# A change to a kernel

A Trainium2 kernel in Tile for eight cores. Each change is traced through the code before it is run; then its result is given, and at the end why.

## The inputs

From the reference program:

~~~python
kernel_name = 'mk_seq_postln_d1_jaxref_r4_91a93c'
~~~

The reference program's inputs, by name, type and shape, before any split over the cores:

~~~text
L0_attn_x: bfloat16 [16, 512, 256]
L0_attn_Wq: bfloat16 [256, 256]
L0_attn_Wk: bfloat16 [256, 256]
L0_attn_Wv: bfloat16 [256, 256]
L0_attn_gq: bfloat16 [16]
L0_attn_gk: bfloat16 [16]
L0_attn_Wo: bfloat16 [256, 256]
L0_attn_bo: bfloat16 [256]
L0_attn_ln_w: bfloat16 [256]
L0_attn_ln_b: bfloat16 [256]
L0_ffn_ln_gamma: bfloat16 [256]
L0_ffn_ln_beta: bfloat16 [256]
L0_ffn_mu: bfloat16 [256, 16, 16]
L0_ffn_scale: bfloat16 [1]
L0_ffn_w1: bfloat16 [16, 256, 64]
L0_ffn_b1: bfloat16 [16, 64]
L0_ffn_w2: bfloat16 [16, 64, 256]
L0_ffn_b2: bfloat16 [16, 256]
~~~

## The kernel

This version passes the check below. Parts that the changes do not touch are left out, as marked.

~~~python
import contextlib
import numpy as np
import ml_dtypes
from concourse import mybir, bass
from concourse.libnrt import get_dma_mask_from_physical, PhysicalAddress, logical_to_physical_core_id
A = mybir.ActivationFunctionType
O = mybir.AluOpType
X = mybir.AxisListType.X
BF = mybir.dt.bfloat16
F32 = mybir.dt.float32
THRESH = 0.29514
SHARP = 15.0
EPS = 1e-5
def input_shard_spec():
    return {"L0_attn_x": (("core_a", "core_b", "hbm"), None, None)}
T_HI = float(np.float32(THRESH).astype(ml_dtypes.bfloat16))
T_LO = THRESH - T_HI
def _consts():
    p = np.arange(128)
    a = np.zeros((128, 262), np.float32)
    a[:, 0:128] = np.eye(128)
    a[:, 128:256] = (p[:, None] // 16 == p[None, :] // 16)
# ... lines 23 to 36 left out
class Counted:
    def __init__(self, eng):
        self.eng, self.cols = eng, 0
    def matmul(self, out, lhsT, rhs, **kw):
        self.cols += int(np.prod(rhs.shape[1:]))
        return self.eng.matmul(out, lhsT=lhsT, rhs=rhs, **kw)
    def transpose(self, out, in_, ident):
        self.cols += 128
        return self.eng.transpose(out, in_, ident)
def kernel(tc, ins, outs):
    nc = tc.nc
    I = {k.replace("L0_", ""): v for k, v in ins.items()}
    out = outs[0]
    x = I["attn_x"]
    V, S, G = nc.vector, nc.scalar, nc.gpsimd
    T = Counted(nc.tensor)
    ET_ = mybir.EngineType
    with contextlib.ExitStack() as es:
        cp = es.enter_context(tc.tile_pool(name="const", bufs=1))
        wk = es.enter_context(tc.tile_pool(name="work", bufs=2))
        ps = es.enter_context(tc.tile_pool(name="psum", bufs=1, space=bass.MemoryType.PSUM))
        es.enter_context(tc.manual_schedule(engines={ET_.Activation, ET_.PE, ET_.DVE, ET_.Pool}))
        banks = {"sc": [ps.tile([128, 1024], F32, name=f"sc{i}") for i in range(2)],
                 "av": [ps.tile([128, 512], F32, name=f"av{i}") for i in range(2)],
                 "mi": [ps.tile([128, 512], F32, name=f"mi{i}") for i in range(2)]}
        turn = {k: 0 for k in banks}
        def psum(kind, shape, dt):
            t = banks[kind][turn[kind] % 2]
            turn[kind] += 1
            n = int(np.prod(shape[1:]))
            ap = t[:] if dt == F32 else t[:].bitcast(dt)
            ap = ap[0:shape[0], 0:n]
            if len(shape) == 3:
                ap = ap.rearrange("p (a b) -> p a b", a=shape[1])
            elif len(shape) == 4:
                ap = ap.rearrange("p (a b c) -> p a b c", a=shape[1], b=shape[2])
            return ap
        def misc(shape, dt=F32):
            return psum("mi", shape, dt)
        def avt(shape, dt=F32):
            return psum("av", shape, dt)
        def big(shape, dt=F32):
            return psum("sc", shape, dt)
        ca, cb = _consts()
        ctab = nc.inline_tensor(ca)
        ctab2 = nc.inline_tensor(cb)
        xt = [cp.tile([128, 4, 256], BF, name=f"x{b}") for b in range(2)]
        xTt = [cp.tile([128, 2, 512], BF, name=f"xT{b}") for b in range(2)]
        xr = [x[b].rearrange("(c p) d -> p c d", p=128) for b in range(2)]
        ct = cp.tile([128, 262], BF, name="ct")
        cu = cp.tile([128, 768], BF, name="cu")
        wqk = cp.tile([128, 2, 512], BF, name="wqk")
        wv = cp.tile([128, 2, 256], BF, name="wv")
        wo = cp.tile([128, 2, 256], BF, name="wo")
        cols = cp.tile([128, 4], BF, name="cols")
        g16 = cp.tile([16, 2], BF, name="g16")
        nc.sync.dma_start(out=xt[0][:, 0:2, :], in_=xr[0][:, 0:2, :])
        S.dma_start(out=ct[:], in_=ctab[:, :])
        nc.sync.dma_start(out=wqk[:, :, 0:256], in_=I["attn_Wq"].rearrange("(k p) n -> p k n", p=128))
        S.dma_start(out=wqk[:, :, 256:512], in_=I["attn_Wk"].rearrange("(k p) n -> p k n", p=128))
# ... lines 97 to 112 left out
        rows = cp.tile([128, 3, 256], BF, name="rows")
        for i, k in enumerate(("attn_bo", "ffn_ln_gamma", "ffn_ln_beta")):
            nc.sync.dma_start(out=rows[:, i, :], in_=I[k].rearrange("(o d) -> o d", o=1).to_broadcast([128, 256]))
        scl = cp.tile([128, 1], BF, name="scl")
        nc.sync.dma_start(out=scl[:], in_=I["ffn_scale"].rearrange("(o d) -> o d", o=1).to_broadcast([128, 1]))
        mu = cp.tile([128, 2, 256], BF, name="mu")
        nc.sync.dma_start(out=mu[:], in_=I["ffn_mu"].rearrange("(k p) e s -> p k (e s)", p=128))
        w1 = cp.tile([128, 2, 16, 64], BF, name="w1")
        for k in range(2):
            nc.sync.dma_start(out=w1[:, k], in_=I["ffn_w1"].rearrange("e (k p) h -> k p e h", p=128)[k])
        w2 = cp.tile([128, 8, 256], BF, name="w2")
        nc.sync.dma_start(out=w2[:], in_=I["ffn_w2"].rearrange("(q two) h d -> (two h) q d", two=2))
        b1 = cp.tile([8, 128], BF, name="b1")
        nc.sync.dma_start(out=b1[:], in_=I["ffn_b1"].rearrange("(q two) h -> q (two h)", two=2))
        b2 = cp.tile([16, 256], BF, name="b2")
        nc.sync.dma_start(out=b2[:], in_=I["ffn_b2"][:, :])
        ztab = nc.inline_tensor(np.zeros((128, 1024), ml_dtypes.bfloat16))
        every = [cp.tile([128, 7, 1024], BF, name=f"every{b}") for b in range(2)]
# ... lines 131 to 135 left out
        warm = cp.tile([128, 512], BF, name="warm")
        V.memset(warm[:].bitcast(U32), 0)
        ident = ct[:, 0:128]
# ... lines 139 to 141 left out
        epst = cp.tile([128, 1], F32, name="epst")
        V.memset(epst[:], EPS)
        ones = cp.tile([128, 128], BF, name="ones")
        V.memset(ones[:], 1.0)
        mk = cp.tile([128, 6], F32, name="mk")
        V.tensor_copy(mk[:], ct[:, 256:262])
        colf = cp.tile([128, 4], F32, name="colf")
        mhalf = cp.tile([128, 8], F32, name="mhalf")
        G.memset(mhalf[:], -0.5)
        onesf = cp.tile([128, 128], F32, name="onesf")
        G.memset(onesf[:], 1.0)
        vpad, hbd = [], []
        for b in range(2):
            vp = cp.tile([128, 4, 2, 256], BF, name=f"vpad{b}")
            G.memset(vp[:].bitcast(U32), 0)
            vpad.append(vp)
        for b in range(2):
            h_ = cp.tile([128, 8, 32], BF, name=f"hbd{b}")
            G.memset(h_[:].bitcast(U32), 0)
            hbd.append(h_)
        qT = [[cp.tile([128, 2, 512], BF, name=f"qT{b}{p}") for p in range(2)] for b in range(2)]
        kT = [[cp.tile([128, 2, 512], BF, name=f"kT{b}{p}") for p in range(2)] for b in range(2)]
        gs = [cp.tile([128, 2, 512], BF, name=f"gs{b}") for b in range(2)]
        xb = [cp.tile([128, 4, 256], F32, name=f"xb{b}") for b in range(2)]
        gqm = [cp.tile([128, 128], BF, name=f"gqm{p}") for p in range(2)]
        gkm = [cp.tile([128, 8], BF, name=f"gkm{p}") for p in range(2)]
        mus = cp.tile([128, 2, 256], BF, name="mus")
        wvp = cp.tile([128, 2, 256], BF, name="wvp")
# ... lines 170 to 173 left out
        sclf = cp.tile([128, 1], F32, name="sclf")
        st = [dict() for _ in range(2)]
        def newton(dst, src, n, pool=False):
            y = dst
            t = wk.tile([128, n], F32, name=f"nt{n}")
            V.tensor_scalar(y.bitcast(I32), src.bitcast(I32), 1, None, O.arith_shift_right)
            V.tensor_scalar(y.bitcast(I32), y.bitcast(I32), -1, 0x5F3759DF, O.mult, O.add)
            for _ in range(2):
                if pool:
                    G.tensor_tensor(t[:], y, y, O.mult)
                    G.tensor_tensor(t[:], t[:], src, O.mult)
                    G.tensor_scalar(t[:], t[:], -0.5, 1.5, O.mult, O.add)
                    G.tensor_tensor(y, t[:], y, O.mult)
                else:
                    V.tensor_tensor(t[:], y, y, O.mult)
                    V.scalar_tensor_tensor(t[:], t[:], -0.5, src, O.mult, O.mult)
                    V.scalar_tensor_tensor(y, t[:], 1.5, y, O.add, O.mult)
        def h16(ap):
            return ap.rearrange("p (h d) -> p h d", d=16)
        def prologue0():
            stats = cp.tile([128, 4, 6], F32, name="stats0")
            mv = cp.tile([128, 4, 2], F32, name="mv0")
            lv = cp.tile([128, 4], F32, name="lv0")
            rs = cp.tile([128, 4], F32, name="rs0")
            xh = wk.tile([128, 4, 256], BF, name="xh0", tag="t_xh", bufs=1)
            xnT = wk.tile([128, 2, 512], BF, name="xnT0", tag="t_xnT", bufs=1)
            sq = wk.tile([128, 4, 512], F32, name="sq0", tag="t_sq", bufs=1)
            ss = cp.tile([128, 128], F32, name="ss0")
            rn = cp.tile([128, 128], F32, name="rn0")
            qkh = wk.tile([128, 4, 512], BF, name="qkh0", tag="t_qkh", bufs=1)
            pqs = []
            def lnorm(h):
                for c in (2 * h, 2 * h + 1):
                    V.bn_stats(stats[:, c, :], xt[0][:, c, :])
                    V.bn_aggr(mv[:, c, :], stats[:, c, :])
                s2 = slice(2 * h, 2 * h + 2)
                S.activation(lv[:, s2], mv[:, s2, 1], A.Ln, bias=epst[:])
                S.activation(rs[:, s2], lv[:, s2], A.Exp, scale=-0.5)
                if h == 0:
                    V.tensor_copy(colf[:], cols[:])
            def project(h):
# ... lines 215 to 225 left out
                for ci in range(2):
                    c = 2 * h + ci
                    pq = (avt if h == 0 else misc)([128, 512])
                    for k in range(2):
                        T.matmul(pq[:], lhsT=xnT[:, k, c * 128:(c + 1) * 128], rhs=wqk[:, k, :], start=k == 0, stop=k == 1)
                    S.activation(sq[:, c, :], pq[:], A.Square)
                    pqs.append(pq)
            def norm():
                def red(c):
                    V.tensor_reduce(ss[:, c * 32:(c + 1) * 32], h16(sq[:, c, :]), X, O.add)
                def rsq(h):
                    sl = slice(64 * h, 64 * h + 64)
                    V.tensor_scalar_max(ss[:, sl], ss[:, sl], 1e-24)
                    S.activation(rn[:, sl], ss[:, sl], A.Ln)
                    S.activation(rn[:, sl], rn[:, sl], A.Exp, scale=-0.5)
                red(0)
                red(1)
                rsq(0)
                red(2)
                mul(0)
                red(3)
                rsq(1)
                S.preload_act_table(A.Sigmoid)
            def mul(h):
                for ci in range(2):
                    c = 2 * h + ci
                    V.tensor_tensor(h16(qkh[:, c, :]), h16(pqs[2 * h + ci][:]),
                                    rn[:, c * 32:(c + 1) * 32].unsqueeze(2).to_broadcast([128, 32, 16]), O.mult)
            def back(h):
                new = big if h == 0 else misc
                tg = []
                for g in range(2):
                    tq = new([128, 2, 256], BF)
                    tg.append(tq)
                    for w in range(2):
                        for ci in range(2):
                            T.transpose(tq[:, w, ci * 128:(ci + 1) * 128], qkh[:, 2 * h + ci, w * 256 + g * 128:w * 256 + (g + 1) * 128], ident)
                yield
                for g in range(2):
                    for p in range(2):
                        dk = kT[0][p][:, g, h * 256:(h + 1) * 256]
                        V.tensor_scalar(dk, tg[g][:, 1, :], mk[:, p:p + 1], mk[:, 4 + p:5 + p], O.mult, O.add)
                    for p in range(2):
                        dq = qT[0][p][:, g, h * 256:(h + 1) * 256]
                        if h == 0 and g == 0:
                            S.activation(dq, tg[g][:, 0, :], A.Identity, scale=mk[:, p:p + 1], bias=mk[:, 2 + p:3 + p])
                        else:
                            V.tensor_scalar(dq, tg[g][:, 0, :], mk[:, p:p + 1], mk[:, 2 + p:3 + p], O.mult, O.add)
                    yield
            return lnorm, project, norm, mul, back
        def gate_consts():
            pg = avt([128, 2])
            T.matmul(pg[:], lhsT=cu[0:16, 512:640], rhs=g16[:], start=True, stop=True)
            yield
            gc = cp.tile([128, 2], F32, name="gc")
            V.tensor_copy(gc[:], pg[:])
            for p in range(2):
                gm = cp.tile([128, 2], F32, name=f"gm{p}")
                V.tensor_scalar(gm[:], gc[:], mk[:, p:p + 1], None, O.mult)
                V.tensor_scalar(gqm[p][:], cu[:, 640:768], gm[:, 0:1], None, O.mult)
                V.tensor_scalar(gkm[p][:], cu[:, 640:768].rearrange("p (h d) -> p h d", d=16)[:, :, 0], gm[:, 1:2], None, O.mult)
        def values(b):
            for c2 in range(2):
                pg = misc([128, 2, 2, 8])
                for c in range(2):
                    cc = c2 * 2 + c
                    for g in range(2):
                        for p in range(2):
                            T.matmul(pg[:, c, g, :], lhsT=kT[b][p][:, g, cc * 128:(cc + 1) * 128], rhs=gkm[p][:], start=p == 0, stop=p == 1)
                pv = misc([128, 2, 256])
                for c in range(2):
                    cc = c2 * 2 + c
                    for k in range(2):
                        T.matmul(pv[:, c, :], lhsT=xTt[b][:, k, cc * 128:(cc + 1) * 128], rhs=wvp[:, k, :], start=k == 0, stop=k == 1)
                gk = wk.tile([128, 2, 16], F32, name="gk")
                V.tensor_copy(gk[:], pg.rearrange("p c g h -> p c (g h)"))
                for q in range(2):
                    dst = vpad[b][:, c2 * 2:c2 * 2 + 2, q, :].rearrange("p c (h q d) -> p c h q d", q=2, d=16)[:, :, :, q, :]
                    sv = pv.rearrange("p c (h q d) -> p c h q d", q=2, d=16)[:, :, :, q, :]
                    sg = gk[:].rearrange("p c (h q) -> p c h q", q=2)[:, :, :, q].unsqueeze(3).to_broadcast([128, 2, 8, 16])
                    V.tensor_tensor(dst, sv, sg, O.mult)
                yield
        def gates(b):
            for g in range(2):
                pg = misc([128, 512])
                for p in range(2):
                    T.matmul(pg[:], lhsT=gqm[p][:], rhs=qT[b][p][:, g, :], start=p == 0, stop=p == 1)
                V.tensor_copy(gs[b][:, g, :], pg[:])
                yield
        def resid(b):
            for c in range(4):
                G.tensor_tensor(xb[b][:, c, :], xt[b][:, c, :], rows[:, 0, :], O.add)
                yield
        def prologue1():
            b = 1
            stats = cp.tile([128, 4, 6], F32, name="stats1")
            mv = cp.tile([128, 4, 2], F32, name="mv1")
            ve = cp.tile([128, 4], F32, name="ve1")
            rs = cp.tile([128, 4], F32, name="rs1")
            xh = wk.tile([128, 4, 256], BF, name="xh1", tag="t_xh", bufs=1)
            xhT = cp.tile([128, 4, 2, 128], BF, name="xhT1")
            xnT = wk.tile([128, 2, 512], BF, name="xnT1", tag="t_xnT", bufs=1)
            for c in range(4):
                V.bn_stats(stats[:, c, :], xt[b][:, c, :])
                V.bn_aggr(mv[:, c, :], stats[:, c, :])
                if c == 1:
                    yield
            V.tensor_scalar(ve[:], mv[:, :, 1], EPS, None, O.add)
            G.tensor_tensor(rs[:], ve[:], mhalf[:, 0:4], O.pow)
            yield
            for c in range(4):
                (V if c < 2 else G).tensor_scalar(xh[:, c, :], xt[b][:, c, :], mv[:, c, 0:1], rs[:, c:c + 1], O.subtract, O.mult)
            nc.sync.dma_start_transpose(out=xhT[:].rearrange("p c k t -> p (c k) t"), in_=xh[:].rearrange("p c d -> p (c d)"))
            yield
            for k in range(2):
                V.tensor_scalar(xnT[:, k, :].rearrange("p (c t) -> p c t", c=4), xhT[:, :, k, :], colf[:, k:k + 1], colf[:, 2 + k:3 + k], O.mult, O.add)
            yield
            ss = cp.tile([128, 128], F32, name="ss1")
            rn = cp.tile([128, 128], F32, name="rn1")
            qr = wk.tile([128, 4, 512], F32, name="qr1", tag="t_sq", bufs=1)
            qkh = wk.tile([128, 4, 512], BF, name="qkh1", tag="t_qkh", bufs=1)
            qkT = cp.tile([128, 4, 4, 128], BF, name="qkT1")
            sqs = {}
            def red(c):
                V.tensor_reduce(ss[:, c * 32:(c + 1) * 32], h16(sqs[c][:]), X, O.add)
            def norm_h():
                V.tensor_scalar_max(ss[:], ss[:], 1e-24)
                newton(rn[:], ss[:], 128)
            def mul_h(h):
                for c in (2 * h, 2 * h + 1):
                    V.tensor_tensor(h16(qkh[:, c, :]), h16(qr[:, c, :]),
                                    rn[:, c * 32:(c + 1) * 32].unsqueeze(2).to_broadcast([128, 32, 16]), O.mult)
                cs = slice(2 * h, 2 * h + 2)
                nc.sync.dma_start_transpose(out=qkT[:, cs].rearrange("p c k t -> p (c k) t"), in_=qkh[:, cs, :].rearrange("p c d -> p (c d)"))
            def split_h(h):
                cs = slice(2 * h, 2 * h + 2)
                for p in range(2):
                    for (dst, off, cc) in ((kT, 2, 4), (qT, 0, 2)):
                        V.tensor_scalar(dst[b][p][:, :, 256 * h:256 * h + 256].rearrange("p g (c t) -> p c g t", c=2), qkT[:, cs, off:off + 2, :], mk[:, p:p + 1], mk[:, cc + p:cc + p + 1], O.mult, O.add)
            for c in range(4):
                pq = misc([128, 512])
                for k in range(2):
                    T.matmul(pq[:], lhsT=xnT[:, k, c * 128:(c + 1) * 128], rhs=wqk[:, k, :], start=k == 0, stop=k == 1)
                if c > 0:
                    red(c - 1)
                V.tensor_copy(qr[:, c, :], pq[:])
                sqs[c] = wk.tile([128, 512], BF, name="sq1")
                G.tensor_tensor(sqs[c][:], qr[:, c, :], qr[:, c, :], O.mult)
                yield
            red(3)
# ... lines 376 to 386 left out
        def scores(b, th, g, s, jp):
            t0 = th * 256
            sc = big([128, 2, 2, 256])
            for par in range(2):
                for jj in range(2):
                    j = jp * 2 + jj
                    T.matmul(sc[:, jj, par, :], lhsT=kT[b][par][32 * j:32 * j + 32, g, s * 128:(s + 1) * 128],
                             rhs=qT[b][par][32 * j:32 * j + 32, g, t0:t0 + 256], start=True, stop=True, tile_position=(32 * j, 0))
            rt = wk.tile([128, 2, 2, 256], BF, name="rt", tag="rt", bufs=14)
            S.activation(rt[:], sc[:], A.Sigmoid, scale=SHARP)
            return rt
        def gather(b, th, g, s, jp, rt):
            key = (b, th, g)
            if key not in avs:
                avs[key] = [avt([128, 512]), 0]
            av, n = avs[key]
            av = av[:, 0:256]
            for jj in range(2):
                for par in range(2):
                    c = 2 * jj + par
                    T.matmul(av[32 * c:32 * c + 32, :], lhsT=vpad[b][:, s, jp, g * 128 + 32 * c:g * 128 + 32 * c + 32],
                             rhs=rt[:, jj, par, :], start=n == 0, stop=n == 7, tile_position=(0, 32 * c))
            avs[key][1] = n + 1
            if n == 7:
                if g == 0:
                    st[b][f"coll{th}"] = cp.tile([128, 2, 256], BF, name=f"coll{b}{th}")
                V.tensor_tensor(st[b][f"coll{th}"][:, g, :], av[:], gs[b][:, g, th * 256:th * 256 + 256], O.mult)
        def post(b, th, tail=False):
            d = st[b]
            if th == 0:
                d["x1"] = cp.tile([128, 4, 256], F32, name=f"x1{b}")
                d["xn"] = cp.tile([128, 4, 256], BF, name=f"xn{b}")
                d["xuT"] = cp.tile([128, 2, 512], BF, name=f"xuT{b}")
            coll = d[f"coll{th}"]
            xu = wk.tile([128, 2, 256], BF, name="xu")
            py = misc([128, 2, 256])
            for cc in range(2):
                for g in range(2):
                    T.matmul(py[:, cc, :], lhsT=coll[:, g, cc * 128:(cc + 1) * 128], rhs=wo[:, g, :], start=g == 0, stop=g == 1)
            yield
            z = wk.tile([128, 2, 256], F32, name="z")
            stt = wk.tile([128, 2, 6], F32, name="stt")
            mv = wk.tile([128, 2, 2], F32, name="mvz")
            vv = wk.tile([128, 2, 2], F32, name="vv")
            rr = wk.tile([128, 2, 2], F32, name="rr")
            for cc in range(2):
                V.tensor_tensor(z[:, cc, :], py[:, cc, :], xb[b][:, th * 2 + cc, :], O.add)
                V.bn_stats(stt[:, cc, :], z[:, cc, :])
                V.bn_aggr(mv[:, cc, :], stt[:, cc, :])
            V.tensor_scalar(vv[:, :, 0], mv[:, :, 1], EPS, None, O.add)
            V.tensor_scalar(vv[:, :, 1], mv[:, :, 1], 1.0 + EPS, EPS * EPS, O.mult, O.add)
            G.tensor_tensor(rr[:], vv[:], mhalf[:, 0:4].rearrange("p (a b) -> p a b", a=2), O.pow)
            yield
            xg = wk.tile([128, 2, 256], F32, name="xg", bufs=1)
            sq = wk.tile([128, 2], F32, name="sqs")
            rn = wk.tile([128, 2], F32, name="rn2")
            for cc in range(2):
                V.scalar_tensor_tensor(xg[:, cc, :], z[:, cc, :], mv[:, cc, 0:1], rows[:, 1, :], O.subtract, O.mult)
            for cc in range(2):
                c = th * 2 + cc
                xn = d["xn"][:, c, :]
                V.scalar_tensor_tensor(xn, xg[:, cc, :], rr[:, cc, 1:2], rows[:, 2, :], O.mult, O.add)
                junk = wk.tile([128, 256], BF, name="junk")
                if tail:
                    S.activation(junk[:], xn, A.Square, accum_out=sq[:, cc:cc + 1])
                else:
                    V.scalar_tensor_tensor(junk[:], xn, 1.0, xn, O.mult, O.mult, accum_out=sq[:, cc:cc + 1])
            V.tensor_scalar_max(sq[:], sq[:], 1e-24)
            G.tensor_tensor(rn[:], sq[:], mhalf[:, 0:2], O.pow)
            yield
            for cc in range(2):
                c = th * 2 + cc
                V.tensor_scalar(xu[:, cc, :], d["xn"][:, c, :], rn[:, cc:cc + 1], None, O.mult)
                if not tail:
                    G.tensor_scalar(d["x1"][:, c, :], z[:, cc, :], mv[:, cc, 0:1], rr[:, cc, 0:1], O.subtract, O.mult)
            d["xu"] = xu
            if tail:
                nb = wk.tile([128, 2], F32, name="nb")
                V.scalar_tensor_tensor(nb[:], mv[:, :, 0], -1.0, rr[:, :, 0], O.mult, O.mult)
                yield
                for cc in range(2):
                    S.activation(d["x1"][:, th * 2 + cc, :], z[:, cc, :], A.Identity, scale=rr[:, cc, 0:1], bias=nb[:, cc:cc + 1])
            yield
        def post_t(b, th, dma=False):
            d = st[b]
            xu = d["xu"]
            if not dma:
                tp = misc([128, 2, 256], BF)
                for k in range(2):
                    for cc in range(2):
                        T.transpose(tp[:, k, cc * 128:(cc + 1) * 128], xu[:, cc, k * 128:(k + 1) * 128], ident)
                V.tensor_copy(d["xuT"][:, :, th * 256:th * 256 + 256], tp[:])
            else:
                for cc in range(2):
                    c = th * 2 + cc
                    nc.sync.dma_start_transpose(out=d["xuT"][:, :, c * 128:(c + 1) * 128], in_=xu[:, cc, :])
        def prep_mu():
            V.tensor_copy(sclf[:], scl[:])
            m2 = wk.tile([128, 2, 256], BF, name="m2")
            G.tensor_tensor(m2[:], mu[:], mu[:], O.mult)
            yield
            pn = misc([128, 2])
            for sh in range(2):
                for k in range(2):
                    T.matmul(pn[:, sh:sh + 1], lhsT=m2[:, k, sh * 128:(sh + 1) * 128], rhs=ones[:, 0:1], start=k == 0, stop=k == 1)
            nm = wk.tile([128, 2], F32, name="nm")
            V.tensor_scalar_max(nm[:], pn[:], 1e-24)
            rm = wk.tile([128, 2], F32, name="rm")
            G.tensor_tensor(rm[:], nm[:], mhalf[:, 0:2], O.pow)
            yield
            V.tensor_scalar(rm[:], rm[:], sclf[:], None, O.mult)
            dg = wk.tile([128, 2, 128], F32, name="dgm")
            for sh in range(2):
                V.tensor_scalar(dg[:, sh, :], ident, rm[:, sh:sh + 1], None, O.mult)
            yield
            pr = misc([128, 256])
            for sh in range(2):
                T.matmul(pr[:, sh * 128:(sh + 1) * 128], lhsT=onesf[:], rhs=dg[:, sh, :], start=True, stop=True)
            for k in range(2):
                V.tensor_tensor(mus[:, k, :], mu[:, k, :], pr[:], O.mult)
            yield
        def logT(dst, b, sh, stop=True):
            for k in range(2):
                T.matmul(dst, lhsT=mus[:, k, sh * 128:(sh + 1) * 128], rhs=st[b]["xuT"][:, k, :], start=k == 0, stop=stop and k == 1)
        def ffn_a(b, tail=False):
            d = st[b]
            xuT = d["xuT"]
            nr = wk.tile([128, 4], F32, name="nr")
            d["dr"] = dr = wk.tile([128, 4, 128], BF, name="dr")
            d["ncx"] = ncx = wk.tile([128, 2], F32, name="ncx")
            if tail:
                d["LT"] = LT = big([128, 2, 512])
                for sh in range(2):
                    logT(LT[:, sh, :], b, sh)
                V.tensor_reduce(ncx[:], LT[:], X, O.max, negate=True)
            else:
                for sh in range(2):
                    LT = misc([128, 512])
                    logT(LT[:], b, sh)
                    V.tensor_reduce(ncx[:, sh:sh + 1], LT[:], X, O.max, negate=True)
                    yield
            for c2 in range(2):
                L = misc([128, 2, 256])
                for c in range(2):
                    for k in range(2):
                        T.matmul(L[:, c, :], lhsT=xuT[:, k, (c2 * 2 + c) * 128:(c2 * 2 + c + 1) * 128], rhs=mus[:, k, :], start=k == 0, stop=k == 1)
                V.tensor_reduce(nr[:, c2 * 2:c2 * 2 + 2], L[:], X, O.max, negate=True)
                for c in range(2):
                    V.tensor_scalar(dr[:, c2 * 2 + c, :], ident, nr[:, c2 * 2 + c:c2 * 2 + c + 1], None, O.mult)
                yield
        def exp_mm(b, tail=False):
            d = st[b]
            if tail:
                LT = [d["LT"][:, 0, :], d["LT"][:, 1, :]]
            else:
                LT = []
# ... lines 543 to 551 left out
        def exps(b):
            d = st[b]
            LT, L2 = d["LTs"], d["L2"]
            d["ET"] = wk.tile([128, 2, 512], BF, name="ET", bufs=1)
            d["CT"] = wk.tile([128, 2, 512], BF, name="CT", bufs=1)
            d["den"] = wk.tile([128, 2], F32, name="den")
            S.preload_act_table(A.Exp)
            for sh in range(2):
                S.activation(d["ET"][:, sh, :], LT[sh], A.Exp, bias=d["ncx"][:, sh:sh + 1], accum_out=d["den"][:, sh:sh + 1])
            S.activation(d["CT"][:], L2[:], A.Exp)
            S.preload_act_table(A.Sigmoid)
        def ffn_b(b, tail=False):
            d = st[b]
            ET, CT, den, xn = d["ET"], d["CT"], d["den"], d["xn"]
            rd = wk.tile([128, 2], F32, name="rd")
            E = wk.tile([128, 2, 4, 128], BF, name="E", bufs=1)
            V.reciprocal(rd[:], den[:])
            for sh in range(2):
                V.tensor_scalar(ET[:, sh, :], ET[:, sh, :], rd[:, sh:sh + 1], None, O.mult)
                if tail:
                    te = misc([128, 4, 128], BF)
                    for c in range(4):
                        T.transpose(te[:, c, :], ET[:, sh, c * 128:(c + 1) * 128], ident)
                    if sh == 0:
                        V.tensor_copy(E[:, sh], te[:])
                    else:
                        S.copy(E[:, sh], te[:])
            if not tail:
                nc.sync.dma_start_transpose(out=E[:].rearrange("p a c t -> p (a c) t"), in_=ET[:].rearrange("p a n -> p (a n)"))
            yield
            sT = wk.tile([128, 2, 256], BF, name="sT")
            for k in range(2):
                pst = misc([128, 256])
                for c in range(4):
                    T.matmul(pst[:].rearrange("p (a s) -> p a s", a=2), lhsT=xn[:, c, k * 128:(k + 1) * 128], rhs=E[:, :, c, :], start=c == 0, stop=c == 3)
                if tail and k == 1:
                    S.copy(sT[:, k, :], pst[:])
                else:
                    V.tensor_copy(sT[:, k, :], pst[:])
            yield
            hp = misc([128, 8, 32])
            T.matmul(hp[:].rearrange("p a b -> p (a b)"), lhsT=b1[:], rhs=sel8, start=True, stop=False, skip_group_check=True)
            for q in range(8):
                for k in range(2):
                    T.matmul(hp[:, q, :], lhsT=w1[:, k, 2 * q:2 * q + 2, :].rearrange("p a b -> p (a b)"), rhs=sT[:, k, 32 * q:32 * q + 32], start=False, stop=k == 1, skip_group_check=True)
            d["hp"] = hp
            cs = misc([128, 4])
            for c in range(4):
                for sh in range(2):
                    T.matmul(cs[:, c:c + 1], lhsT=CT[:, sh, c * 128:(c + 1) * 128], rhs=ones[:, 0:1], start=sh == 0, stop=sh == 1)
            d["rc"] = wk.tile([128, 4], F32, name="rc")
            V.reciprocal(d["rc"][:], cs[:])
            yield
        def erf(b):
            d = st[b]
            d["er"] = wk.tile([128, 8, 32], F32, name="er")
            S.activation(d["er"][:], d["hp"][:], A.Erf, scale=float(1.0 / np.sqrt(2.0)))
        def ffn_c(b, tail=False):
            d = st[b]
            er, hp, CT, rc, x1 = d["er"], d["hp"], d["CT"], d["rc"], d["x1"]
            for i in range(2):
                V.scalar_tensor_tensor(hbd[b][64 * i:64 * i + 64, :, 16 * i:16 * i + 16], er[64 * i:64 * i + 64, :, 16 * i:16 * i + 16], 1.0,
                                       hp[64 * i:64 * i + 64, :, 16 * i:16 * i + 16], O.add, O.mult)
            yield
            so = misc([128, 2, 256])
            for sh in range(2):
                T.matmul(so[:, sh, :], lhsT=sel16[:, sh * 128:(sh + 1) * 128], rhs=b2[:], start=sh == 0, stop=False, skip_group_check=True)
            for q in range(8):
                r = 32 * (q % 4)
                T.matmul(so[r:r + 32, q // 4, :], lhsT=hbd[b][:, q, :], rhs=w2[:, q, :], start=False, stop=True, skip_group_check=True, tile_position=(0, r))
            sos = wk.tile([128, 2, 256], BF, name="sos")
            V.tensor_scalar(sos[:], so[:], 0.5, None, O.mult)
            yield
            d["fin"] = fin = cp.tile([128, 4, 256], BF, name=f"fin{b}")
            for h in range(2):
                po = misc([128, 2, 256])
                for ci in range(2):
                    c = 2 * h + ci
                    for sh in range(2):
                        T.matmul(po[:, ci, :], lhsT=CT[:, sh, c * 128:(c + 1) * 128], rhs=sos[:, sh, :], start=sh == 0, stop=sh == 1)
                z = wk.tile([128, 2, 256], F32, name="z2")
                stt = wk.tile([128, 2, 6], F32, name="stt2")
                mv = wk.tile([128, 2, 2], F32, name="mvz2")
                vv = wk.tile([128, 2], F32, name="vv2")
                rr = wk.tile([128, 2], F32, name="rr2")
                for ci in range(2):
                    c = 2 * h + ci
                    V.scalar_tensor_tensor(z[:, ci, :], po[:, ci, :], rc[:, c:c + 1], x1[:, c, :], O.mult, O.add)
                    V.bn_stats(stt[:, ci, :], z[:, ci, :])
                    V.bn_aggr(mv[:, ci, :], stt[:, ci, :])
                V.tensor_scalar(vv[:], mv[:, :, 1], EPS, None, O.add)
                G.tensor_tensor(rr[:], vv[:], mhalf[:, 0:2], O.pow)
                yield
                for ci in range(2):
                    V.tensor_scalar(fin[:, 2 * h + ci, :], z[:, ci, :], mv[:, ci, 0:1], rr[:, ci:ci + 1], O.subtract, O.mult)
        def send(cc_, b, slot, c0, c1):
            fin = st[b]["fin"]
            for arm in tc.SwitchCoreId([ET_.Pool], n=128):
                r = arm.logical % 8
                if r == 0:
                    if slot == 0:
                        cc_.wait_entry_barrier(synchronizes=[every[b][:]])
                    cc_.wait_inc(cc_.sems[slot], 80, acquire=[every[b][:, :, c0 * 256:c1 * 256]])
                    continue
                dst = PhysicalAddress.from_phys(logical_to_physical_core_id(arm.logical - r))
                m = get_dma_mask_from_physical(int(arm) % 128, dst.phys)
                cc_.remote_dma(every[b][:, r - 1, c0 * 256:c1 * 256], fin[:, c0:c1, :].rearrange("p c d -> p (c d)"),
                               remote_sem=cc_.sems[slot], pid=dst.pnc, routing_id=dst.rid, dma_engine_mask=m)
        def store(b, c0, c1):
            fin = st[b]["fin"]
            nc.sync.dma_start(out=out[b].rearrange("(c p) d -> p c d", p=128)[:, c0:c1, :], in_=fin[:, c0:c1, :])
            for r in range(1, 8):
                nc.sync.dma_start(out=out[2 * r + b].rearrange("(c p) d -> p c d", p=128)[:, c0:c1, :],
                                  in_=every[b][:, r - 1, c0 * 256:c1 * 256].rearrange("p (c d) -> p c d", d=256))
        def run(gen):
            for _ in gen:
                pass
        def nx(gen):
            next(gen, None)
        wp = big([128, 2, 512])
        def heat(n):
            for i in range(n):
                T.matmul(wp[:, i % 2, :], lhsT=warm[:, 0:128], rhs=warm[:], start=True, stop=True)
        heat(11)
        lnorm, project, norm, mul, back = prologue0()
# ... lines 677 to 682 left out
        for b in range(2):
            order += [(b, 0, g, s, jp) for g in range(2) for s in range(2) for jp in range(2)]
            order += [(b, 0, g, s, jp) for g in range(2) for s in range(2, 4) for jp in range(2)]
            order += [(b, 1, g, s, jp) for g in range(2) for s in range(4) for jp in range(2)]
        rts, done = {}, [0]
        def sc_(i):
            if i < 64:
                rts[i] = scores(*order[i])
        def av_(hi):
            while done[0] < min(hi, 64):
                gather(*order[done[0]], rts.pop(done[0]))
                done[0] += 1
        def spin(n, dst):
            for _ in range(n):
                nc.tensor.matmul(dst, lhsT=warm[:, 0:128], rhs=warm[:, 0:256], start=False, stop=True, skip_group_check=True)
        def idle_av():
            if done[0] < 64:
                key = order[done[0]][:3]
                bank = avs[key][0] if key in avs else banks["av"][turn["av"] % 2][:]
            else:
                bank = banks["av"][turn["av"] % 2][:]
            return bank[:, 256:512]
        heat(6)
        norm()
        b0 = back(0)
        nx(b0)
        gcs = gate_consts()
        nx(gcs)
        nx(b0)
        spin(5, banks["av"][1][:, 256:512])
        sc_(0)
        nx(b0)
        plan = {}
        def at(slot, fn, *args):
            plan.setdefault(slot, []).append((fn, args))
        def seq(gen, *slots):
            for i in slots:
                at(i, nx, gen)
        at(0, mul, 1)
        p1 = prologue1()
        seq(p1, 1, 2, 5, 10, 11, 13, 15, 17, 19, 20, 21, 24, 25)
        seq(back(1), 3, 3, 4)
        seq(gcs, 4)
        v0, v1 = values(0), values(1)
        seq(v0, 6, 8)
        seq(resid(0), 6, 7, 8, 9)
        seq(gates(0), 9, 10)
        seq(resid(1), 22, 23, 24, 25)
        pm = prep_mu()
        seq(pm, 12, 14, 16, 18)
        po = {(b, th): post(b, th, (b, th) == (1, 1)) for b in range(2) for th in range(2)}
        seq(po[0, 0], 22, 23, 26, 28)
        at(28, post_t, 0, 0, True)
        seq(v1, 30, 32)
        seq(gates(1), 33, 34)
        seq(po[0, 1], 36, 37, 39, 41)
        at(42, post_t, 0, 1)
        fa = [ffn_a(0), ffn_a(1, True)]
        fb = [ffn_b(0), ffn_b(1, True)]
        fc = [ffn_c(0), ffn_c(1, True)]
        seq(fa[0], 44, 45, 46, 47)
        at(49, exp_mm, 0)
        at(49, exps, 0)
        seq(fb[0], 50, 53, 55)
        at(56, erf, 0)
        seq(po[1, 0], 51, 52, 54, 57)
        at(58, post_t, 1, 0, True)
        seq(fc[0], 57, 58, 60, 62, 63)
        cum = 0
        for i in range(64):
            sc_(i + 1)
            T.cols, n0 = 0, done[0]
            for fn, args in plan.get(i, []):
                fn(*args)
            bg = T.cols
            if i >= 8 and i % 2 == 0:
                av_(min(i, 4 * (i - 7)))
            cum += 256 + bg + 256 * (done[0] - n0) - 860
            if cum < 0:
                n = -(-(-cum) // 256)
                spin(n, idle_av())
                cum += 256 * n
            cum = min(cum, 256)
        with tc.collective(replica_groups=[list(range(8))], shared_outs=[every[0][:]], sems=1) as cc_:
            send(cc_, 0, 0, 0, 4)
        store(0, 0, 4)
        av_(64)
        nx(po[1, 1])
        nx(po[1, 1])
        nx(po[1, 1])
        nx(po[1, 1])
        post_t(1, 1)
        run(po[1, 1])
        run(fa[1])
        exp_mm(1, True)
        exps(1)
        run(fb[1])
        erf(1)
        run(fc[1])
        with tc.collective(replica_groups=[list(range(8))], shared_outs=[every[1][:]], sems=2, stream="late") as cc_:
            send(cc_, 1, 0, 0, 2)
# ... lines 784 to 787 left out
~~~

## The check

Each version is built for the chip and then run in the instruction-level simulator with its race detector on. The run must end, and the outputs must be finite and agree with the reference within bounds. A version can fail by a data race, a semaphore race, a deadlock, NaN or inf, wrong values, a read of memory that it has not written, or a refusal by the build. The simulator fills memory that was never written with NaN and refuses most reads of bytes that still belong to an earlier tile. Tile gives a tile its slot at its first write; tiles of one tag take their slots in the order in which the code first writes them, while other ready work may be reordered; a deadlock over slots is found when the kernel is built.

## Change 1, to the kernel above

~~~diff
--- before.py
+++ after.py
@@ -60,8 +60,17 @@
                  "av": [ps.tile([128, 512], F32, name=f"av{i}") for i in range(2)],
                  "mi": [ps.tile([128, 512], F32, name=f"mi{i}") for i in range(2)]}
         turn = {k: 0 for k in banks}
+        held = {}
+        def hold(ap):
+            held["last"] = held["mi"]
+            return ap
+        def release():
+            held["last"] = None
         def psum(kind, shape, dt):
+            if kind == "mi" and held.get("last") == turn[kind] % 2:
+                turn[kind] += 1
             t = banks[kind][turn[kind] % 2]
+            held[kind] = turn[kind] % 2
             turn[kind] += 1
             n = int(np.prod(shape[1:]))
             ap = t[:] if dt == F32 else t[:].bitcast(dt)
@@ -162,7 +171,6 @@
         qT = [[cp.tile([128, 2, 512], BF, name=f"qT{b}{p}") for p in range(2)] for b in range(2)]
         kT = [[cp.tile([128, 2, 512], BF, name=f"kT{b}{p}") for p in range(2)] for b in range(2)]
         gs = [cp.tile([128, 2, 512], BF, name=f"gs{b}") for b in range(2)]
-        xb = [cp.tile([128, 4, 256], F32, name=f"xb{b}") for b in range(2)]
         gqm = [cp.tile([128, 128], BF, name=f"gqm{p}") for p in range(2)]
         gkm = [cp.tile([128, 8], BF, name=f"gkm{p}") for p in range(2)]
         mus = cp.tile([128, 2, 256], BF, name="mus")
@@ -244,8 +252,10 @@
                 red(2)
                 mul(0)
                 red(3)
+                yield
                 rsq(1)
                 S.preload_act_table(A.Sigmoid)
+                yield
             def mul(h):
                 for ci in range(2):
                     c = 2 * h + ci
@@ -312,10 +322,6 @@
                     T.matmul(pg[:], lhsT=gqm[p][:], rhs=qT[b][p][:, g, :], start=p == 0, stop=p == 1)
                 V.tensor_copy(gs[b][:, g, :], pg[:])
                 yield
-        def resid(b):
-            for c in range(4):
-                G.tensor_tensor(xb[b][:, c, :], xt[b][:, c, :], rows[:, 0, :], O.add)
-                yield
         def prologue1():
             b = 1
             stats = cp.tile([128, 4, 6], F32, name="stats1")
@@ -334,11 +340,11 @@
             G.tensor_tensor(rs[:], ve[:], mhalf[:, 0:4], O.pow)
             yield
             for c in range(4):
-                (V if c < 2 else G).tensor_scalar(xh[:, c, :], xt[b][:, c, :], mv[:, c, 0:1], rs[:, c:c + 1], O.subtract, O.mult)
+                V.tensor_scalar(xh[:, c, :], xt[b][:, c, :], mv[:, c, 0:1], rs[:, c:c + 1], O.subtract, O.mult)
             nc.sync.dma_start_transpose(out=xhT[:].rearrange("p c k t -> p (c k) t"), in_=xh[:].rearrange("p c d -> p (c d)"))
             yield
             for k in range(2):
-                V.tensor_scalar(xnT[:, k, :].rearrange("p (c t) -> p c t", c=4), xhT[:, :, k, :], colf[:, k:k + 1], colf[:, 2 + k:3 + k], O.mult, O.add)
+                (V if k == 0 else G).tensor_scalar(xnT[:, k, :].rearrange("p (c t) -> p c t", c=4), xhT[:, :, k, :], colf[:, k:k + 1], colf[:, 2 + k:3 + k], O.mult, O.add)
             yield
             ss = cp.tile([128, 128], F32, name="ss1")
             rn = cp.tile([128, 128], F32, name="rn1")
@@ -353,7 +359,7 @@
                 newton(rn[:], ss[:], 128)
             def mul_h(h):
                 for c in (2 * h, 2 * h + 1):
-                    V.tensor_tensor(h16(qkh[:, c, :]), h16(qr[:, c, :]),
+                    (V if c % 2 == 0 else G).tensor_tensor(h16(qkh[:, c, :]), h16(qr[:, c, :]),
                                     rn[:, c * 32:(c + 1) * 32].unsqueeze(2).to_broadcast([128, 32, 16]), O.mult)
                 cs = slice(2 * h, 2 * h + 2)
                 nc.sync.dma_start_transpose(out=qkT[:, cs].rearrange("p c k t -> p (c k) t"), in_=qkh[:, cs, :].rearrange("p c d -> p (c d)"))
@@ -361,7 +367,7 @@
                 cs = slice(2 * h, 2 * h + 2)
                 for p in range(2):
                     for (dst, off, cc) in ((kT, 2, 4), (qT, 0, 2)):
-                        V.tensor_scalar(dst[b][p][:, :, 256 * h:256 * h + 256].rearrange("p g (c t) -> p c g t", c=2), qkT[:, cs, off:off + 2, :], mk[:, p:p + 1], mk[:, cc + p:cc + p + 1], O.mult, O.add)
+                        (V if p == 0 else G).tensor_scalar(dst[b][p][:, :, 256 * h:256 * h + 256].rearrange("p g (c t) -> p c g t", c=2), qkT[:, cs, off:off + 2, :], mk[:, p:p + 1], mk[:, cc + p:cc + p + 1], O.mult, O.add)
             for c in range(4):
                 pq = misc([128, 512])
                 for k in range(2):
@@ -417,55 +423,72 @@
                 d["x1"] = cp.tile([128, 4, 256], F32, name=f"x1{b}")
                 d["xn"] = cp.tile([128, 4, 256], BF, name=f"xn{b}")
                 d["xuT"] = cp.tile([128, 2, 512], BF, name=f"xuT{b}")
+            xu = wk.tile([128, 2, 256], BF, name="xu")
+            assert held.get('last') is None
+            py = hold(misc([128, 2, 256]))
+            for cc in range(2):
+                T.matmul(py[:, cc, :], lhsT=ident, rhs=xt[b][:, th * 2 + cc, :], start=cc == 0, stop=False, skip_group_check=True)
+                T.matmul(py[:, cc, :], lhsT=ones[0:1, :], rhs=rows[0:1, 0, :], start=False, stop=False, skip_group_check=True)
+            if tail:
+                yield
             coll = d[f"coll{th}"]
-            xu = wk.tile([128, 2, 256], BF, name="xu")
-            py = misc([128, 2, 256])
-            for cc in range(2):
-                for g in range(2):
-                    T.matmul(py[:, cc, :], lhsT=coll[:, g, cc * 128:(cc + 1) * 128], rhs=wo[:, g, :], start=g == 0, stop=g == 1)
-            yield
-            z = wk.tile([128, 2, 256], F32, name="z")
+            for g in range(2):
+                for cc in range(2):
+                    T.matmul(py[:, cc, :], lhsT=coll[:, g, cc * 128:(cc + 1) * 128], rhs=wo[:, g, :], start=False, stop=g == 1, skip_group_check=True)
+            yield
             stt = wk.tile([128, 2, 6], F32, name="stt")
             mv = wk.tile([128, 2, 2], F32, name="mvz")
             vv = wk.tile([128, 2, 2], F32, name="vv")
             rr = wk.tile([128, 2, 2], F32, name="rr")
+            sn = wk.tile([128, 2], F32, name="sn")
             for cc in range(2):
-                V.tensor_tensor(z[:, cc, :], py[:, cc, :], xb[b][:, th * 2 + cc, :], O.add)
-                V.bn_stats(stt[:, cc, :], z[:, cc, :])
+                V.bn_stats(stt[:, cc, :], py[:, cc, :])
+            for cc in range(2):
                 V.bn_aggr(mv[:, cc, :], stt[:, cc, :])
             V.tensor_scalar(vv[:, :, 0], mv[:, :, 1], EPS, None, O.add)
             V.tensor_scalar(vv[:, :, 1], mv[:, :, 1], 1.0 + EPS, EPS * EPS, O.mult, O.add)
             G.tensor_tensor(rr[:], vv[:], mhalf[:, 0:4].rearrange("p (a b) -> p a b", a=2), O.pow)
+            if not tail:
+                G.tensor_tensor(sn[:], vv[:, :, 0], rr[:, :, 0], O.mult)
+                G.tensor_tensor(sn[:], sn[:], rr[:, :, 1], O.mult)
             yield
             xg = wk.tile([128, 2, 256], F32, name="xg", bufs=1)
             sq = wk.tile([128, 2], F32, name="sqs")
             rn = wk.tile([128, 2], F32, name="rn2")
             for cc in range(2):
-                V.scalar_tensor_tensor(xg[:, cc, :], z[:, cc, :], mv[:, cc, 0:1], rows[:, 1, :], O.subtract, O.mult)
+                if tail:
+                    V.scalar_tensor_tensor(xg[:, cc, :], py[:, cc, :], mv[:, cc, 0:1], rows[:, 1, :], O.subtract, O.mult)
+                else:
+                    x1 = d["x1"][:, th * 2 + cc, :]
+                    V.tensor_scalar(x1, py[:, cc, :], mv[:, cc, 0:1], rr[:, cc, 0:1], O.subtract, O.mult)
+                    G.tensor_tensor(xg[:, cc, :], x1, rows[:, 1, :], O.mult)
+            if not tail:
+                release()
+                yield
             for cc in range(2):
-                c = th * 2 + cc
-                xn = d["xn"][:, c, :]
-                V.scalar_tensor_tensor(xn, xg[:, cc, :], rr[:, cc, 1:2], rows[:, 2, :], O.mult, O.add)
-                junk = wk.tile([128, 256], BF, name="junk")
+                xn = d["xn"][:, th * 2 + cc, :]
+                V.scalar_tensor_tensor(xn, xg[:, cc, :], rr[:, cc, 1:2] if tail else sn[:, cc:cc + 1], rows[:, 2, :], O.mult, O.add)
                 if tail:
+                    junk = wk.tile([128, 256], BF, name="junk")
                     S.activation(junk[:], xn, A.Square, accum_out=sq[:, cc:cc + 1])
-                else:
+            if not tail:
+                for cc in range(2):
+                    xn = d["xn"][:, th * 2 + cc, :]
+                    junk = wk.tile([128, 256], BF, name="junk")
                     V.scalar_tensor_tensor(junk[:], xn, 1.0, xn, O.mult, O.mult, accum_out=sq[:, cc:cc + 1])
             V.tensor_scalar_max(sq[:], sq[:], 1e-24)
             G.tensor_tensor(rn[:], sq[:], mhalf[:, 0:2], O.pow)
             yield
             for cc in range(2):
-                c = th * 2 + cc
-                V.tensor_scalar(xu[:, cc, :], d["xn"][:, c, :], rn[:, cc:cc + 1], None, O.mult)
-                if not tail:
-                    G.tensor_scalar(d["x1"][:, c, :], z[:, cc, :], mv[:, cc, 0:1], rr[:, cc, 0:1], O.subtract, O.mult)
+                V.tensor_scalar(xu[:, cc, :], d["xn"][:, th * 2 + cc, :], rn[:, cc:cc + 1], None, O.mult)
             d["xu"] = xu
             if tail:
                 nb = wk.tile([128, 2], F32, name="nb")
                 V.scalar_tensor_tensor(nb[:], mv[:, :, 0], -1.0, rr[:, :, 0], O.mult, O.mult)
                 yield
                 for cc in range(2):
-                    S.activation(d["x1"][:, th * 2 + cc, :], z[:, cc, :], A.Identity, scale=rr[:, cc, 0:1], bias=nb[:, cc:cc + 1])
+                    S.activation(d["x1"][:, th * 2 + cc, :], py[:, cc, :], A.Identity, scale=rr[:, cc, 0:1], bias=nb[:, cc:cc + 1])
+                release()
             yield
         def post_t(b, th, dma=False):
             d = st[b]
@@ -580,16 +603,17 @@
                 nc.sync.dma_start_transpose(out=E[:].rearrange("p a c t -> p (a c) t"), in_=ET[:].rearrange("p a n -> p (a n)"))
             yield
             sT = wk.tile([128, 2, 256], BF, name="sT")
+            pst = misc([128, 2, 256])
             for k in range(2):
-                pst = misc([128, 256])
                 for c in range(4):
-                    T.matmul(pst[:].rearrange("p (a s) -> p a s", a=2), lhsT=xn[:, c, k * 128:(k + 1) * 128], rhs=E[:, :, c, :], start=c == 0, stop=c == 3)
+                    T.matmul(pst[:, k, :].rearrange("p (a s) -> p a s", a=2), lhsT=xn[:, c, k * 128:(k + 1) * 128], rhs=E[:, :, c, :], start=c == 0, stop=c == 3)
                 if tail and k == 1:
-                    S.copy(sT[:, k, :], pst[:])
+                    S.copy(sT[:, k, :], pst[:, k, :])
                 else:
-                    V.tensor_copy(sT[:, k, :], pst[:])
-            yield
-            hp = misc([128, 8, 32])
+                    V.tensor_copy(sT[:, k, :], pst[:, k, :])
+            yield
+            assert held.get('last') is None
+            hp = hold(misc([128, 8, 32]))
             T.matmul(hp[:].rearrange("p a b -> p (a b)"), lhsT=b1[:], rhs=sel8, start=True, stop=False, skip_group_check=True)
             for q in range(8):
                 for k in range(2):
@@ -612,6 +636,7 @@
             for i in range(2):
                 V.scalar_tensor_tensor(hbd[b][64 * i:64 * i + 64, :, 16 * i:16 * i + 16], er[64 * i:64 * i + 64, :, 16 * i:16 * i + 16], 1.0,
                                        hp[64 * i:64 * i + 64, :, 16 * i:16 * i + 16], O.add, O.mult)
+            release()
             yield
             so = misc([128, 2, 256])
             for sh in range(2):
@@ -702,16 +727,19 @@
             else:
                 bank = banks["av"][turn["av"] % 2][:]
             return bank[:, 256:512]
-        heat(6)
-        norm()
+        heat(5)
+        nrm = norm()
+        nx(nrm)
         b0 = back(0)
         nx(b0)
         gcs = gate_consts()
         nx(gcs)
         nx(b0)
-        spin(5, banks["av"][1][:, 256:512])
+        nx(nrm)
+        spin(7, banks["av"][1][:, 256:512])
         sc_(0)
         nx(b0)
+        spin(7, banks["av"][1][:, 256:512])
         plan = {}
         def at(slot, fn, *args):
             plan.setdefault(slot, []).append((fn, args))
@@ -720,34 +748,34 @@
                 at(i, nx, gen)
         at(0, mul, 1)
         p1 = prologue1()
-        seq(p1, 1, 2, 5, 10, 11, 13, 15, 17, 19, 20, 21, 24, 25)
-        seq(back(1), 3, 3, 4)
-        seq(gcs, 4)
+        seq(p1, 1, 2)
+        seq(gcs, 3)
+        seq(p1, 4, 8, 9, 10, 11, 12, 14, 15, 16, 20, 21)
+        seq(back(1), 3, 4, 5)
         v0, v1 = values(0), values(1)
-        seq(v0, 6, 8)
-        seq(resid(0), 6, 7, 8, 9)
-        seq(gates(0), 9, 10)
-        seq(resid(1), 22, 23, 24, 25)
+        seq(v0, 6, 7)
+        seq(gates(0), 10, 12)
         pm = prep_mu()
-        seq(pm, 12, 14, 16, 18)
+        seq(pm, 15, 17, 18, 19)
         po = {(b, th): post(b, th, (b, th) == (1, 1)) for b in range(2) for th in range(2)}
-        seq(po[0, 0], 22, 23, 26, 28)
-        at(28, post_t, 0, 0, True)
-        seq(v1, 30, 32)
-        seq(gates(1), 33, 34)
-        seq(po[0, 1], 36, 37, 39, 41)
+        seq(po[0, 0], 20, 21, 23, 24, 26)
+        at(26, post_t, 0, 0, True)
+        seq(v1, 24, 25)
+        seq(gates(1), 27, 28)
+        seq(po[0, 1], 35, 36, 37, 39, 41)
         at(42, post_t, 0, 1)
         fa = [ffn_a(0), ffn_a(1, True)]
         fb = [ffn_b(0), ffn_b(1, True)]
         fc = [ffn_c(0), ffn_c(1, True)]
-        seq(fa[0], 44, 45, 46, 47)
-        at(49, exp_mm, 0)
-        at(49, exps, 0)
-        seq(fb[0], 50, 53, 55)
-        at(56, erf, 0)
-        seq(po[1, 0], 51, 52, 54, 57)
-        at(58, post_t, 1, 0, True)
-        seq(fc[0], 57, 58, 60, 62, 63)
+        seq(fa[0], 43, 44, 45, 46)
+        at(48, exp_mm, 0)
+        at(48, exps, 0)
+        seq(fb[0], 49, 52)
+        seq(po[1, 0], 51, 52, 53, 54, 56)
+        seq(fb[0], 54)
+        at(55, erf, 0)
+        at(56, post_t, 1, 0, True)
+        seq(fc[0], 56, 57, 59, 61, 62)
         cum = 0
         for i in range(64):
             sc_(i + 1)
@@ -757,7 +785,7 @@
             bg = T.cols
             if i >= 8 and i % 2 == 0:
                 av_(min(i, 4 * (i - 7)))
-            cum += 256 + bg + 256 * (done[0] - n0) - 860
+            cum += 256 + bg + 256 * (done[0] - n0) - 880
             if cum < 0:
                 n = -(-(-cum) // 256)
                 spin(n, idle_av())
@@ -766,11 +794,10 @@
         with tc.collective(replica_groups=[list(range(8))], shared_outs=[every[0][:]], sems=1) as cc_:
             send(cc_, 0, 0, 0, 4)
         store(0, 0, 4)
+        nx(po[1, 1])
         av_(64)
-        nx(po[1, 1])
-        nx(po[1, 1])
-        nx(po[1, 1])
-        nx(po[1, 1])
+        for _ in range(4):
+            nx(po[1, 1])
         post_t(1, 1)
         run(po[1, 1])
         run(fa[1])
~~~

### Trace

1. Hunks in order.
- `psum` gains `held`, `hold`, `release`: "mi" bank choice skips a held bank.
- `xb` and `resid` go.
- `norm` becomes a generator with two yields.
- `prologue1`: xh all on V; half of xnT, `mul_h` and `split_h` on G.
- placeholder
- `ffn_b`: pst becomes one [128,2,256] tile; hp is held and released in `ffn_c`.
- Driver: new heat/spin counts, slots, 880 for 860, and `nx(po[1, 1])` before `av_(64)`.

2. The bank chooser. Say turn=0: misc gives bank 0, `held["mi"]`=0, turn=1, then `hold` sets last=0. Next misc: 1%2≠0, bank 1, turn=2. Next: 2%2==0 equals last, so turn=3, bank 1. Thus every misc in a held window lands in the one free bank. With last None, `None == 0` is False. Two simultaneously live misc tiles inside a window would therefore overwrite each other; the windows need listing.

3. Windows. Non-tail `post` segments: (1) hold and matmuls, (2) stats, (3) x1, xg, `release()`, (4) xn, rn, (5) xu. So po[0,0] at 20,21,23,24,26 holds 20 to 23; po[0,1] at 35,36,37 holds 35 to 37; po[1,0] at 51,52,53 holds 51 to 53. hp is held from fb[0]'s third segment (49, 52, 54), and fc[0] at 56 releases it. At 54 and 51 nothing is held, so both asserts hold.

4. Which users keep two misc tiles live? `values` does (pg, pv; gk is copied after pv's matmuls): slots 6, 7, 24, 25. Slot 24 comes after the release at 23, so both banks are in turn. `back(1)` keeps two tiles from 3 to 5; `values(0)` starts at 6, and `gcs` at 3 uses no mi bank. `exp_mm(0)` at 48 is partly left out; no window covers 48. p1's tail at 14 to 21 is partly left out too; only 20 and 21 fall in a window, and any misc there would get the free bank. fb[0] at 52 takes the single pst in the free bank, and at 54 cs takes the bank opposite hp. No clash in the printed lines.

5. mul(1) at slot 0 reads pqs[2], pqs[3], in mi banks. No misc use stands between project(1) and slot 0 in the printed lines. Closed.

6. py accumulation. cc=0 ident has start=True and clears the written-bits of the whole bank; the ones/rows matmul adds to columns 0:256. cc=1 ident has start=False, finds clear bits in 256:512 and overwrites; the rest adds. The Trainium skill's PSUM page gives exactly this idiom: `first_mm` on the first matmul in the bank only, disjoint columns. The wo matmuls all have start=False. Does anything clear py's bits meanwhile? Only a start or a bf16 transpose in that bank would, and it is held; spins go to av banks. Value: `ident`.T @ xt is x by token, ones[0:1].T @ rows[0:1,0] is bo on every token, K=1 both sides at partition 0. It equals the former xb + py.

7. Coverage of coll. Gathers done are 16 at i=16, 32 at i=32, 48 at i=48; posts at 20, 35, 51 follow. For (1,1) the first `nx` runs only the ident part, since `if tail: yield` precedes `coll = d[...]`; after `av_(64)` the second reads coll1. The remaining calls: coll, stats, xg/xn, xu+nb. post_t(1,1) then has d["xu"] and takes the bank opposite py; `run` does the Identity on py and releases. Then run(fa[1]) and exp_mm(1) start unheld.

8. Algebra of the non-tail branch. x1=(z−mu)·rr0, xg=x1·gamma, sn=vv0·rr0·rr1=sqrt(vv0)·rr1. So xg·sn=(z−mu)·rr1·gamma, as before. vv1 = var(1+EPS)+EPS² is unchanged. The tail keeps rr1 with unnormalised xg. x1 exists from th==0. `sn` in the tail is made but neither written nor read; under the slot-at-first-write rule it takes no slot.

9. Legality. G's new operands (xhT, qr, qkT, x1, rows, vv, rr) are all SBUF. V's new py reads pair one PSUM tensor with SBUF ones. pointer scalars colf and mk are F32. S Identity reads PSUM, legal. sn, rr and xg on Pool are same-partition.

10. pst: could V read half 0 while PE writes half 1 in one bank? The PSUM page says that collides. All of it is one tile, and Tile serialises same-bank pairs of two engines within a tensor, so the k=1 matmuls wait for the V copy; in the tail the S copy follows those matmuls and hence V's read. k=1's start clears bits of finished columns only. py reads by V then S are chained through nb. The erf read of hp by S precedes V's read through er.

11. norm. Segment one: red(0), red(1), rsq(0), red(2), mul(0), red(3); it precedes back(0)'s transposes of qkh chunks 0 and 1. Segment two: rsq(1) and the Sigmoid preload, before `sc_(0)`; rn's second half is ready for mul(1) at slot 0. The intervening Identity sits between Exp and Ln; Identity is in every set.

12. Early spins. Both hit av1 columns 256:512 with start=False and a zero stationary; columns hold finite earlier data, and the first gather's start clears bits on columns used separately. sc_(0) takes sc1 after tg[0] was read; tg[1] in sc0 is read by the third `nx(b0)` before sc_(1). If gcs's pg shares a bank, it sits in columns 0:2, untouched by the spin.

13. Slots for readers. gkm, gqm at 3; values(0) at 6; first gather at i=8. gates(0) at 10 and 12; gather 11 (g=0, n=7) runs in slot 12 after the plan, gather 15 at 16. back(1) ends at 5; score index 8 is issued in slot 7. p1 keeps 13 segments: 1,2 and eleven more, ending at 21; values(1) at 24, gates(1) at 27, score 32 in slot 31. mus is done at 19, ffn_a at 43 after post_t at 42. fc[0] has five slots, so fin is complete at 62 before send.

14. Tags. qkh1's first write comes after back(1)'s transposes at 3; qr1 at 9 follows red(3). xg with bufs=1 is read in the next segment, in the tail in the same one, before another post. sq1 with two slots: c=2 writes after red(0) issued at c=1. Each slot's earlier readers precede its next first write in program order, so no cycle appears. SBUF shrinks by xb and z.

15. Transposing DMAs all stay on nc.sync, one stream; the remote send keeps its code, and Tile orders transposes against it.

16. Weighing. No fault was found. The riskiest new access is the long-lived py and hp in a two-bank rotation; it is closed by `if kind == "mi" and held.get("last") == turn[kind] % 2` with the slot windows of steps 3 and 4. The remaining doubt is the partly left-out prologue1 tail. Forecast: the version passes.

Verdict before the run: it passes the check (chance of passing: 88 in 100).

### Result

The version passed the check.

## Why change 1 passed

A near version read memory that it had not written, or went out of bounds:

~~~text
concourse.bass_interp.WorkerFailure: Worker process crashed during simulation: 1 (exit code 1), 2 (exit code 1), 3 (exit code 1), 4 (exit code 1), 5 (exit code 1), 6 (exit code 1), 7 (exit code 1), 8 (exit code 1)
Worker 1 raised RuntimeError: Attempt to read data for sbuf tensor gs0_210 (id: 45) accessed memory that's uninitialized
(The other workers' errors are in this exception's `raised`, and on stderr.)
~~~

From that version to this one:

~~~diff
--- before.py
+++ after.py
@@ -755,5 +755,5 @@
         v0, v1 = values(0), values(1)
         seq(v0, 6, 7)
-        seq(gates(0), 13, 14)
+        seq(gates(0), 10, 12)
         pm = prep_mu()
         seq(pm, 15, 17, 18, 19)
~~~

The place where the near version broke is the slot of `gates(0)`. Its first segment writes `gs[0][:, 0, :]`, its second `gs[0][:, 1, :]`. The readers are the closing multiplies of `gather`, `gs[b][:, g, th * 256:th * 256 + 256]`, run when `n == 7`. By `order`, the (0,0) group with g=0 ends at gather 11 and with g=1 at gather 15.

`av_(min(i, 4 * (i - 7)))` raises the count to 4 at slot 8, 10 at 10, 12 at 12, 14 at 14 and 16 at 16. Gather 11 is therefore issued in slot 12, after that slot's plan, and gather 15 in slot 16. `seq(gates(0), 10, 12)` puts both writes ahead of them.

The near version had `seq(gates(0), 13, 14)`: half 0 was written one slot after gather 11 read it, while half 1 at 14 was still in time. The message names `gs0_210`, "uninitialized"; it does not name the reader, but the printed code reads `gs` only in the closing multiply of `gather`, and gather 11's is the only one placed ahead of its write.

The deciding rule comes from the code: the slot loop fixes the order in which instructions are written, and the read must follow its producer. The check fails a version that reads memory it has not written, and that is how the breach showed. In the kernel before the change, `seq(gates(0), 9, 10)` protected the read.

On a chip. No chip run of this version is shown, and a pass in the simulator leaves that open.

The trace in hindsight. Step 13 decided it: "gather 11 (g=0, n=7) runs in slot 12 after the plan, gather 15 at 16", against writes at 10 and 12. The recount agrees: 10 gathers are done after slot 10, 12 after slot 12, 16 after slot 16. It closes in half a line the very margin the near version lost.

Step 12's parity of the big and av banks and step 5's free mi banks rest on the left-out parts of `project` and of the driver; step 4 leaves `exp_mm` and the end of `prologue1` open. The pass settles these doubts for the simulator only.

To carry over. When a change moves background work between slots of a software schedule, work out for each moved producer the slot in which its first reader is issued, including whether the reader comes before or after the plan of that slot.
